# Two-layer embedding field-interaction network with a three-layer MLP head

A Trainium2 kernel in raw Bass, and a series of changes to it. Each change is traced through the code, then its result is given.

The kernel gathers 40 embeddings of width 32 for each of 512 examples, in 32 chunks of 16 examples, through `rows` and a DRAM scratch into two halves of `x3`. Each of 16 bodies runs 28 steps (the last one 24, without the closing layer 0): layer 1 of an even chunk around layer 0 of the next odd chunk, then layer 1 of that odd chunk around layer 0 of the next even one. In a step the tensor queue spreads selected fields into one of two `spread` slots and VectorE multiplies them by `x3` or `h`. Steps marked V or P are split into `zh` and `zl` for three f32r matmuls per tile, while N steps go through `zn` as plain fp32; both sum into `acc0` or `acc1`. Counting semaphores and each queue's own order sequence the work, and as the Trainium skill's TensorE page states that matmuls complete in program order, the increment on a step's last matmul covers the whole step.

## The inputs

The reference program's inputs, by name, type and shape:

~~~text
dense_ctx: float32 [512, 16]
ids: int32 [512, 40]
tbl_0: float32 [1250, 32]
tbl_1: float32 [1000, 32]
tbl_2: float32 [1250, 32]
tbl_3: float32 [12500, 32]
tbl_4: float32 [1000, 32]
tbl_5: float32 [12500, 32]
tbl_6: float32 [125000, 32]
tbl_7: float32 [12500, 32]
tbl_8: float32 [125000, 32]
tbl_9: float32 [12500, 32]
tbl_10: float32 [12500, 32]
tbl_11: float32 [125000, 32]
tbl_12: float32 [1000, 32]
tbl_13: float32 [1250, 32]
tbl_14: float32 [12500, 32]
tbl_15: float32 [12500, 32]
tbl_16: float32 [1000, 32]
tbl_17: float32 [1000, 32]
tbl_18: float32 [1250, 32]
tbl_19: float32 [1000, 32]
tbl_20: float32 [125000, 32]
tbl_21: float32 [1250, 32]
tbl_22: float32 [12500, 32]
tbl_23: float32 [12500, 32]
tbl_24: float32 [12500, 32]
tbl_25: float32 [1250, 32]
tbl_26: float32 [12500, 32]
tbl_27: float32 [1000, 32]
tbl_28: float32 [1000, 32]
tbl_29: float32 [125000, 32]
tbl_30: float32 [1000, 32]
tbl_31: float32 [125000, 32]
tbl_32: float32 [1250, 32]
tbl_33: float32 [12500, 32]
tbl_34: float32 [12500, 32]
tbl_35: float32 [1250, 32]
tbl_36: float32 [1250, 32]
tbl_37: float32 [12500, 32]
tbl_38: float32 [12500, 32]
tbl_39: float32 [1000, 32]
W_top1: float32 [208, 512]
b_top1: float32 [512]
W_top2: float32 [512, 256]
b_top2: float32 [256]
W_top3: float32 [256, 1]
L0_rec_W0: float32 [40, 40, 128]
L0_rec_b0: float32 [128]
L0_rec_W1: float32 [40, 64, 128]
L0_rec_b1: float32 [128]
~~~

## The kernel

This version passes the check below.

~~~python
import concourse.bass as bass
import numpy as np
from concourse import mybir
from contextlib import ExitStack
B, F, D = 512, 40, 32
S0, S1 = 128, 128
HALF = S0 // 2
DENSE, N1, N2 = 16, 512, 256
CB = 16
COLS = CB * D
CHUNKS = B // CB
ROWS = CB * F
GATHERS = ROWS // 128
FG = 128 // CB
K0 = 3 * F
T0 = (F // 2 + 1) // 3
T1 = F // 2
SPLIT = 2 * F
L0_STEPS, L1_STEPS = (T0 + 1) // 2, T1 // 2
L0_AT = 5
PER_CHUNK = L0_STEPS + L1_STEPS
BODY = 2 * PER_CHUNK
BODIES = CHUNKS // 2
PRE = L0_STEPS
LEAD = 4
NR = 2
NZ = 4
NH = 7
WHO = "VPVPNPVPVPNPVP"
RELU0_AT = 12
RELU1_AT = 4
SUM0_AT, SUM1_AT = 1, 6
SPLIT_HIGH_AT, SPLIT_AT = 9, 11
TAKE_AT = 1
def kind_of(k):
    q, r = divmod(k, PER_CHUNK)
    if L0_AT <= r < L0_AT + L0_STEPS:
        return 0, 1 - q, r - L0_AT
    return 1, q, r if r < L0_AT else r - L0_STEPS
def tiles_of(layer, s):
    count = T0 if layer == 0 else T1
    return [t for t in (2 * s, 2 * s + 1) if t < count]
def who(k):
    return WHO[k % PER_CHUNK]
NATIVES = [k for k in range(BODY) if who(k) == "N"]
def build(nc, idx_in, base_in, table, sel0_in, sel1_in, w0a_in, w0b_in, w1_in, b0_in, b1_in, neg_in,
          dense_in, wt1_in, bt1_in, wt2_in, bt2_in, wt3_in, out):
    f32, f32r, i32, u32 = mybir.dt.float32, mybir.dt.float32r, mybir.dt.int32, mybir.dt.uint32
    ALU, ACT, AX = mybir.AluOpType, mybir.ActivationFunctionType, mybir.AxisListType
    scratch = nc.dram_tensor("gathered_rows", [CHUNKS * GATHERS * 128, D], f32, kind="Internal").ap()
    ctx = ExitStack()
    with ctx:
        def sb(name, shape, dt=f32):
            return ctx.enter_context(nc.sbuf_tensor(name, shape, dt))
        def sem(name):
            return ctx.enter_context(nc.semaphore(name))
        idx_raw = sb("idx_raw", [128, CHUNKS * GATHERS], i32)
        idx_base = sb("idx_base", [128, CHUNKS * GATHERS], i32)
        idx = sb("idx", [128, CHUNKS * GATHERS], i32)
        idx_slot = sb("idx_slot", [128, 2, GATHERS], i32)
        rows = sb("rows", [128, 2, GATHERS * D])
        x3 = sb("x3", [K0, 2, COLS])
        x_high = sb("x_high", [SPLIT, COLS], f32r)
        xs = sb("xs", [SPLIT, 2, COLS], f32r)
        neg = sb("neg", [SPLIT, 1])
        raw0 = sb("raw0", [K0, T0 * S0])
        raw0b = sb("raw0b", [K0, T0 * S0])
        raw1 = sb("raw1", [128, T1 * S1])
        w0h, w0l = sb("w0h", [K0, T0, S0], f32r), sb("w0l", [K0, T0, S0], f32r)
        w1h, w1l = sb("w1h", [128, T1, S1], f32r), sb("w1l", [128, T1, S1], f32r)
        sel_raw = sb("sel_raw", [SPLIT, T1 * 128])
        sel0_raw = sb("sel0_raw", [SPLIT, T0 * K0])
        sel0 = sb("sel0", [SPLIT, T0, K0], f32r)
        sel1 = sb("sel1", [SPLIT, T1, 128], f32r)
        b0, b1 = sb("b0", [128, 1]), sb("b1", [128, 1])
        wt1 = sb("wt1", [128, 2, N1])
        wt2 = sb("wt2", [128, N1 // 128, N2])
        wt3 = sb("wt3", [128, N2 // 128])
        bt1, bt2 = sb("bt1", [128, N1 // 128]), sb("bt2", [128, N2 // 128])
        z = sb("z", [128, NZ, 2, COLS])
        zn = sb("zn", [128, len(NATIVES), 2, COLS])
        zh = sb("zh", [128, NH, 2, COLS], f32r)
        zl = sb("zl", [128, NH, 2, COLS], f32r)
        h = sb("h", [128, 2, COLS])
        direct0 = sb("direct0", [128, COLS])
        direct1 = sb("direct1", [128, COLS])
        feat = sb("feat", [128, 2, B])
        a1 = sb("a1", [128, N1 // 128, B])
        a2 = sb("a2", [128, N2 // 128, B])
        y = sb("y", [1, B])
        spread = ctx.enter_context(nc.psum_tensor("spread", [128, NR, 2, COLS], f32))
        acc0 = ctx.enter_context(nc.psum_tensor("acc0", [128, COLS], f32))
        acc1 = ctx.enter_context(nc.psum_tensor("acc1", [128, 2, COLS], f32))
        idx_loaded, idx_ready, idx_copied = sem("idx_loaded"), sem("idx_ready"), sem("idx_copied")
        gathered = [sem("gathered_even"), sem("gathered_odd")]
        stored = [sem("stored_even"), sem("stored_odd")]
        x3_loaded = [sem("x3_loaded_even"), sem("x3_loaded_odd")]
        sel_loaded, w0_loaded, w1_loaded, top_loaded = (
            sem("sel_loaded"), sem("w0_loaded"), sem("w1_loaded"), sem("top_loaded"))
        small_loaded = sem("small_loaded")
        sel0_ready, sel1_ready = sem("sel0_ready"), sem("sel1_ready")
        w0_sum, w0_high, w0_ready = sem("w0_sum"), sem("w0_high"), sem("w0_ready")
        w1_high, w1_ready = sem("w1_high"), sem("w1_ready")
        feat_clear = sem("feat_clear")
        high_done, xs_done = sem("high_done"), sem("xs_done")
        spread_done, mul_done, round_done = sem("spread_done"), sem("mul_done"), sem("round_done")
        low_vector, low_pool = sem("low_vector"), sem("low_pool")
        main_done = sem("main_done")
        h_done, direct0_done, direct1_done = sem("h_done"), sem("direct0_done"), sem("direct1_done")
        sum0_done, sum1_done = sem("sum0_done"), sem("sum1_done")
        top_mm, top_act, y_stored = sem("top_mm"), sem("top_act"), sem("y_stored")
        def steps(it, k):
            return BODY * it + (PRE + k + 1)
        def count(it, k, names):
            def upto(n):
                return sum(who(j) in names for j in range(n))
            return upto(BODY) * it + (upto(BODY + k + 1) - upto(BODY - PRE))
        def need(eng, s, value):
            if not isinstance(value, int) or value > 0:
                eng.wait_ge(s, value)
        def need_low(eng, it, k):
            eng.wait_ge(low_pool if who(k) == "P" else low_vector, count(it, k, who(k)))
        def product(k, p, n):
            if who(k) == "N":
                return zn[0:p, NATIVES.index(k % BODY), 0:n, :]
            return z[0:p, slot(k, NZ), 0:n, :]
        def slot(k, n):
            return (PRE + k) % n
        def pair(ap, p, n):
            return ap[0:p, 0:n, :]
        def spread_x(it, k, kind=None):
            layer, q, s = kind or kind_of(k)
            cit = it + 1 if (k >= PER_CHUNK and layer == 0 and kind is None) else it
            tiles = tiles_of(layer, s)
            if s == 0 and layer == 0:
                nc.tensor.wait_ge(xs_done, 2 * cit + (q + 1))
            need(nc.tensor, mul_done, steps(it, k - NR))
            for n, t in enumerate(tiles):
                m = K0 if layer == 0 else 128
                sel = sel0 if layer == 0 else sel1
                mm = nc.tensor.matmul(spread[0:m, slot(k, NR), n, :], sel[:, t, :], xs[:, q, :],
                                      start=True, stop=True)
            mm.then_inc(spread_done, 1)
        def multiply(it, k, kind=None):
            layer, q, s = kind or kind_of(k)
            cit = it + 1 if (k >= PER_CHUNK and layer == 0 and kind is None) else it
            n, p = len(tiles_of(layer, s)), K0 if layer == 0 else 128
            if layer == 1 and s == 0:
                nc.vector.wait_ge(h_done, 2 * (2 * cit + q + 1))
            if who(k) == "N":
                need(nc.vector, main_done, steps(it, k - BODY))
            else:
                last = k - NZ
                while who(last) == "N":
                    last -= NZ
                if last >= -PRE or not isinstance(it, int) or it > 0:
                    need_low(nc.vector, it, last)
            nc.vector.wait_ge(spread_done, steps(it, k))
            same = (x3 if layer == 0 else h)[0:p, q, :].unsqueeze(1).broadcast_to([p, n, COLS])
            nc.vector.tensor_tensor(product(k, p, n), spread[0:p, slot(k, NR), 0:n, :], same,
                                    ALU.mult).then_inc(mul_done, 1)
        def round_high(it, k, kind=None):
            layer, q, s = kind or kind_of(k)
            n, p = len(tiles_of(layer, s)), K0 if layer == 0 else 128
            if who(k) == "N":
                return
            need(nc.scalar, main_done, steps(it, k - NH))
            nc.scalar.wait_ge(mul_done, steps(it, k))
            nc.scalar.activation(zh[0:p, slot(k, NH), 0:n, :], product(k, p, n),
                                 ACT.Copy).then_inc(round_done, 1)
        def subtract(eng, it, k, kind=None):
            layer, q, s = kind or kind_of(k)
            n, p = len(tiles_of(layer, s)), K0 if layer == 0 else 128
            need(eng, main_done, steps(it, k - NH))
            eng.wait_ge(round_done, count(it, k, "VP"))
            eng.tensor_tensor(zl[0:p, slot(k, NH), 0:n, :], product(k, p, n),
                              zh[0:p, slot(k, NH), 0:n, :].bitcast(f32),
                              ALU.subtract).then_inc(low_pool if who(k) == "P" else low_vector, 1)
        def contract(it, k, kind=None):
            layer, q, s = kind or kind_of(k)
            cit = it + 1 if (k >= PER_CHUNK and layer == 0 and kind is None) else it
            tiles = tiles_of(layer, s)
            p, wh, wl = (K0, w0h, w0l) if layer == 0 else (128, w1h, w1l)
            acc = acc0[:, :] if layer == 0 else acc1[:, q, :]
            if s == 0:
                if layer == 0:
                    need(nc.tensor, direct0_done, 2 * cit + q)
                else:
                    need(nc.tensor, direct1_done, 2 * cit + (q - 1))
            last = (T0 if layer == 0 else T1) - 1
            if who(k) == "N":
                nc.tensor.wait_ge(mul_done, steps(it, k))
                w = raw0 if layer == 0 else raw1
                for n, t in enumerate(tiles):
                    mm = nc.tensor.matmul(acc, w[:, t * S0:(t + 1) * S0], product(k, p, 2)[:, n, :],
                                          start=(t == 0), stop=(t == last))
                mm.then_inc(main_done, 1)
                return
            need_low(nc.tensor, it, k)
            for n, t in enumerate(tiles):
                high, low = zh[0:p, slot(k, NH), n, :], zl[0:p, slot(k, NH), n, :]
                nc.tensor.matmul(acc, wh[:, t, :], high, start=(t == 0), stop=False)
                nc.tensor.matmul(acc, wh[:, t, :], low, start=False, stop=False)
                mm = nc.tensor.matmul(acc, wl[:, t, :], high, start=False, stop=(t == last))
            mm.then_inc(main_done, 1)
        def take_indices(cit, q):
            pool = nc.gpsimd
            need(pool, stored[q], 16 * cit)
            col = (cit * 2 + q) * GATHERS
            pool.tensor_copy(idx_slot[:, q, :], idx[:, bass.ds(col, GATHERS)]).then_inc(idx_copied, 1)
            pool.wait_ge(idx_copied, 2 * cit + (q + 1))
        def fetch_rows(q, g):
            nc.gpsimd.indirect_dma_start(rows[:, q, g * D:(g + 1) * D], None, table,
                                         bass.IndirectOffsetOnAxis(ap=idx_slot[:, q, g:g + 1].bitcast(u32), axis=0),
                                         ).then_inc(gathered[q], 16)
        def turn_rows(cit, q):
            sp = nc.sync
            at, rows_in, rows_out = (cit * 2 + q) * GATHERS * 128, 16 * GATHERS * (cit + 1), 16 * (cit + 1)
            chunk = scratch[bass.ds(at, GATHERS * 128), :]
            sp.wait_ge(gathered[q], rows_in)
            sp.dma_start(chunk.rearrange("(g p) d -> p g d", p=128),
                         rows[:, q, :].rearrange("p (g d) -> p g d", d=D)).then_inc(stored[q], 16)
            sp.wait_ge(stored[q], rows_out)
            for copy in range(3):
                sp.dma_start(x3[copy * F:(copy + 1) * F, q, :],
                             chunk.rearrange("(f b) d -> f (b d)", b=CB)).then_inc(x3_loaded[q], 16)
        def split_x_high(cit, q):
            nc.scalar.wait_ge(x3_loaded[q], 48 * (cit + 1))
            need(nc.scalar, xs_done, 2 * cit + q)
            nc.scalar.activation(x_high[:, :], x3[0:SPLIT, q, :], ACT.Copy).then_inc(high_done, 1)
        def split_x(cit, q, reuse=None):
            nc.vector.wait_ge(high_done, 2 * cit + (q + 1))
            if reuse is not None:
                nc.vector.wait_ge(spread_done, reuse)
            nc.vector.scalar_tensor_tensor(xs[:, q, :], x_high[:, :].bitcast(f32), neg[:, 0:1], x3[0:SPLIT, q, :],
                                           ALU.mult, ALU.add).then_inc(xs_done, 1)
        def finish_layer0(cit, q, main, h_free):
            act = nc.scalar
            act.wait_ge(main_done, main)
            if h_free is not None:
                act.wait_ge(mul_done, h_free)
            act.activation(h[0:HALF, q, :], acc0[0:HALF, :], ACT.Relu, bias=b0[0:HALF, :]).then_inc(h_done, 1)
            act.activation(h[HALF:128, q, :], acc0[0:HALF, :], ACT.Relu, bias=b0[0:HALF, :]).then_inc(h_done, 1)
            need(act, sum0_done, 2 * cit + q)
            act.activation(direct0[HALF:128, :], acc0[HALF:128, :], ACT.Relu,
                           bias=b0[HALF:128, :]).then_inc(direct0_done, 1)
        def finish_layer1(cit, q, main):
            act = nc.scalar
            act.wait_ge(main_done, main)
            need(act, sum1_done, 2 * cit + q)
            act.activation(direct1[:, :], acc1[:, q, :], ACT.Relu, bias=b1[:, :]).then_inc(direct1_done, 1)
        def sum_lanes0(cit, q):
            nc.vector.wait_ge(direct0_done, 2 * cit + (q + 1))
            nc.vector.tensor_reduce(feat[HALF:128, 0, bass.ds((cit * 2 + q) * CB, CB)],
                                    direct0[HALF:128, :].rearrange("p (b d) -> p b d", d=D),
                                    AX.X, ALU.add).then_inc(sum0_done, 1)
        def sum_lanes1(cit, q):
            nc.vector.wait_ge(direct1_done, 2 * cit + (q + 1))
            nc.vector.tensor_reduce(feat[:, 1, bass.ds((cit * 2 + q) * CB, CB)],
                                    direct1[:, :].rearrange("p (b d) -> p b d", d=D),
                                    AX.X, ALU.add).then_inc(sum1_done, 1)
        def body_kinds(last):
            if not last:
                return [kind_of(k) for k in range(BODY)]
            return [kind_of(k) for k in range(PER_CHUNK)] + [(1, 1, s) for s in range(L1_STEPS)]
        PRE_KINDS = [(0, 0, s) for s in range(L0_STEPS)]
        L0_END = L0_AT + L0_STEPS - 1
        def tensor_body(it, first=False, last=False):
            kinds = body_kinds(last)
            for k, kind in enumerate(kinds):
                ahead = k + LEAD
                if ahead < len(kinds):
                    spread_x(it, ahead, kinds[ahead] if last and ahead >= PER_CHUNK else None)
                elif not last:
                    follow(it, ahead)
                contract(it, k, kind if last and k >= PER_CHUNK else None)
        def follow(it, ahead):
            layer, q, s = kind_of(ahead - BODY)
            nc.tensor.wait_ge(mul_done, steps(it, ahead - NR))
            for n, t in enumerate(tiles_of(layer, s)):
                mm = nc.tensor.matmul(spread[:, slot(ahead, NR), n, :], sel1[:, t, :], xs[:, q, :],
                                      start=True, stop=True)
            mm.then_inc(spread_done, 1)
        def vector_body(it, first=False, last=False):
            kinds = body_kinds(last)
            for k, kind in enumerate(kinds):
                special = kind if last and k >= PER_CHUNK else None
                multiply(it, k, special)
                if who(k - 1) == "V" and not (k == 0 and first):
                    subtract(nc.vector, it, k - 1, kinds[k - 1] if k and last and k - 1 >= PER_CHUNK else
                             kind_of(BODY - 1) if k == 0 else None)
                c, r = divmod(k, PER_CHUNK)
                if r == SUM0_AT:
                    sum_lanes0(it, c)
                if r == SUM1_AT and not (first and c == 0):
                    sum_lanes1(it if c == 1 else it - 1, 1 - c)
                if r == SPLIT_AT and not last:
                    split_x(it + 1, c, steps(it, c * PER_CHUNK + PER_CHUNK - 1))
            if last:
                k = len(kinds) - 1
                if who(k) == "V":
                    subtract(nc.vector, it, k, kinds[k])
                sum_lanes1(it, 1)
        def scalar_body(it, first=False, last=False):
            kinds = body_kinds(last)
            for k, kind in enumerate(kinds):
                round_high(it, k, kind if last and k >= PER_CHUNK else None)
                c, r = divmod(k, PER_CHUNK)
                if r == RELU1_AT and not (first and c == 0):
                    finish_layer1(it if c == 1 else it - 1, 1 - c, steps(it, c * PER_CHUNK - 1))
                if r == SPLIT_HIGH_AT and not last:
                    split_x_high(it + 1, c)
                if r == RELU0_AT and not (last and c == 1):
                    free = steps(it, c * PER_CHUNK - 1) if not (first and c == 0) else None
                    finish_layer0(it if c == 0 else it + 1, 1 - c, steps(it, c * PER_CHUNK + L0_END), free)
            if last:
                finish_layer1(it, 1, steps(it, len(kinds) - 1))
        def pool_body(it, first=False, last=False):
            kinds = body_kinds(last)
            for k, kind in enumerate(kinds):
                c, r = divmod(k, PER_CHUNK)
                if r == TAKE_AT and not last:
                    take_indices(it + 1, c)
                if who(k) == "P":
                    subtract(nc.gpsimd, it, k, kind if last and k >= PER_CHUNK else None)
                if TAKE_AT <= r < TAKE_AT + GATHERS and not last:
                    fetch_rows(c, r - TAKE_AT)
        def sync_body(it, first=False, last=False):
            for c in range(2):
                turn_rows(it + 1, c)
        block = ctx.enter_context(nc.Block())
        @block.sync
        def _(sp):
            sp.dma_start(idx_raw[:, :], idx_in).then_inc(idx_loaded, 16)
            sp.dma_start(idx_base[:, :], base_in).then_inc(idx_loaded, 16)
            sp.dma_start(neg[:, :], neg_in).then_inc(small_loaded, 16)
            sp.dma_start(b0[:, :], b0_in).then_inc(small_loaded, 16)
            sp.dma_start(b1[:, :], b1_in).then_inc(small_loaded, 16)
            sp.dma_start(sel0_raw[:, :], sel0_in).then_inc(sel_loaded, 16)
            sp.dma_start(raw0[:, :], w0a_in).then_inc(w0_loaded, 16)
            sp.dma_start(raw0b[:, :], w0b_in).then_inc(w0_loaded, 16)
            turn_rows(0, 0)
            turn_rows(0, 1)
            sp.wait_ge(feat_clear, 1)
            sp.dma_start(feat[0:DENSE, 0, :], dense_in).then_inc(top_loaded, 16)
            sp.dma_start(wt1[0:DENSE, 0, :], wt1_in[S1 + HALF:S1 + HALF + DENSE, :]).then_inc(top_loaded, 16)
            sp.dma_start(wt1[HALF:128, 0, :], wt1_in[0:HALF, :]).then_inc(top_loaded, 16)
            sp.dma_start(wt1[:, 1, :], wt1_in[HALF:HALF + S1, :]).then_inc(top_loaded, 16)
            sp.dma_start(wt2[:, :, :], wt2_in.rearrange("(t p) n -> p t n", p=128)).then_inc(top_loaded, 16)
            sp.dma_start(wt3[:, :], wt3_in).then_inc(top_loaded, 16)
            sp.dma_start(bt1[:, :], bt1_in).then_inc(top_loaded, 16)
            sp.dma_start(bt2[:, :], bt2_in).then_inc(top_loaded, 16)
            sync_body(0, first=True)
            with sp.Fori(1, BODIES - 1) as it:
                sync_body(it)
            sp.wait_ge(top_act, N1 // 128 + N2 // 128 + 1)
            sp.dma_start(out, y[:, :]).then_inc(y_stored, 16)
            sp.wait_ge(y_stored, 16)
        @block.gpsimd
        def _(pool):
            pool.wait_ge(idx_loaded, 32)
            pool.tensor_tensor(idx[:, :], idx_raw[:, :], idx_base[:, :], ALU.add).then_inc(idx_ready, 1)
            pool.wait_ge(idx_ready, 1)
            for q in range(2):
                take_indices(0, q)
                for g in range(GATHERS):
                    fetch_rows(q, g)
            for s in range(PRE):
                if who(s - PRE) == "P":
                    subtract(pool, 0, s - PRE, PRE_KINDS[s])
            pool_body(0, first=True)
            with pool.Fori(1, BODIES - 1) as it:
                pool_body(it)
            pool_body(BODIES - 1, last=True)
        @block.scalar
        def _(act):
            act.dma_start(sel_raw[:, :], sel1_in).then_inc(w1_loaded, 16)
            act.dma_start(raw1[:, :], w1_in).then_inc(w1_loaded, 16)
            act.wait_ge(sel_loaded, 16)
            act.activation(sel0[:, :, :].rearrange("p t m -> p (t m)"), sel0_raw[:, :],
                           ACT.Copy).then_inc(sel0_ready, 1)
            act.wait_ge(w0_sum, 1)
            act.activation(w0h[:, :, :].rearrange("p t m -> p (t m)"), raw0[:, :],
                           ACT.Copy).then_inc(w0_high, 1)
            split_x_high(0, 0)
            act.wait_ge(w1_loaded, 32)
            act.activation(w1h[:, :, :].rearrange("p t m -> p (t m)"), raw1[:, :],
                           ACT.Copy).then_inc(w1_high, 1)
            act.activation(sel1[:, :, :].rearrange("p t m -> p (t m)"), sel_raw[:, :],
                           ACT.Copy).then_inc(sel1_ready, 1)
            split_x_high(0, 1)
            for s in range(PRE):
                round_high(0, s - PRE, PRE_KINDS[s])
            act.wait_ge(small_loaded, 48)
            finish_layer0(0, 0, steps(0, -1), None)
            scalar_body(0, first=True)
            with act.Fori(1, BODIES - 1) as it:
                scalar_body(it)
            scalar_body(BODIES - 1, last=True)
            act.wait_ge(top_loaded, 8 * 16)
            for m in range(N1 // 128):
                act.wait_ge(top_mm, m + 1)
                act.activation(a1[:, m, :], spread[:, m // 2, m % 2, :], ACT.Relu,
                               bias=bt1[:, m:m + 1]).then_inc(top_act, 1)
            for m in range(N2 // 128):
                act.wait_ge(top_mm, N1 // 128 + m + 1)
                act.activation(a2[:, m, :], acc1[:, m, :], ACT.Relu, bias=bt2[:, m:m + 1]).then_inc(top_act, 1)
            act.wait_ge(top_mm, N1 // 128 + N2 // 128 + 1)
            act.activation(y[:, :], acc0[0:1, :], ACT.Copy).then_inc(top_act, 1)
        @block.vector
        def _(dve):
            dve.memset(feat[:, :, :], 0.0)
            dve.memset(wt1[:, 0, :], 0.0).then_inc(feat_clear, 1)
            dve.wait_ge(w0_loaded, 32)
            dve.tensor_tensor(raw0[:, :], raw0[:, :], raw0b[:, :], ALU.add).then_inc(w0_sum, 1)
            dve.wait_ge(w0_high, 1)
            dve.tensor_tensor(w0l[:, :, :].rearrange("p t m -> p (t m)"), raw0[:, :],
                              w0h[:, :, :].rearrange("p t m -> p (t m)").bitcast(f32),
                              ALU.subtract).then_inc(w0_ready, 1)
            dve.wait_ge(small_loaded, 48)
            split_x(0, 0)
            dve.wait_ge(w1_high, 1)
            dve.tensor_tensor(w1l[:, :, :].rearrange("p t m -> p (t m)"), raw1[:, :],
                              w1h[:, :, :].rearrange("p t m -> p (t m)").bitcast(f32),
                              ALU.subtract).then_inc(w1_ready, 1)
            split_x(0, 1)
            for s in range(PRE):
                multiply(0, s - PRE, PRE_KINDS[s])
                if s and who(s - 1 - PRE) == "V":
                    subtract(dve, 0, s - 1 - PRE, PRE_KINDS[s - 1])
            if who(-1) == "V":
                subtract(dve, 0, -1, PRE_KINDS[-1])
            vector_body(0, first=True)
            with dve.Fori(1, BODIES - 1) as it:
                vector_body(it)
            vector_body(BODIES - 1, last=True)
        @block.tensor
        def _(pe):
            pe.wait_ge(sel0_ready, 1)
            for s in range(PRE):
                spread_x(0, s - PRE, PRE_KINDS[s])
            pe.wait_ge(w0_ready, 1)
            pe.wait_ge(sel1_ready, 1)
            for k in range(NR):
                spread_x(0, k)
            for s in range(PRE):
                contract(0, s - PRE, PRE_KINDS[s])
            for k in range(NR, LEAD):
                spread_x(0, k)
            pe.wait_ge(w1_ready, 1)
            tensor_body(0, first=True)
            with pe.Fori(1, BODIES - 1) as it:
                tensor_body(it)
            tensor_body(BODIES - 1, last=True)
            pe.wait_ge(top_loaded, 8 * 16)
            pe.wait_ge(sum0_done, CHUNKS)
            pe.wait_ge(sum1_done, CHUNKS)
            for m in range(N1 // 128):
                for t in range(2):
                    mm = pe.matmul(spread[:, m // 2, m % 2, :], wt1[:, t, m * 128:(m + 1) * 128], feat[:, t, :],
                                   start=(t == 0), stop=(t == 1))
                mm.then_inc(top_mm, 1)
            pe.wait_ge(top_act, N1 // 128)
            for m in range(N2 // 128):
                for t in range(N1 // 128):
                    mm = pe.matmul(acc1[:, m, :], wt2[:, t, m * 128:(m + 1) * 128], a1[:, t, :],
                                   start=(t == 0), stop=(t == N1 // 128 - 1))
                mm.then_inc(top_mm, 1)
            pe.wait_ge(top_act, N1 // 128 + N2 // 128)
            for t in range(N2 // 128):
                mm = pe.matmul(acc0[0:1, :], wt3[:, t:t + 1], a2[:, t, :], start=(t == 0),
                               stop=(t == N2 // 128 - 1))
            mm.then_inc(top_mm, 1)
def kernel(**inputs):
    import concourse.bacc as bacc
    from concourse.bass_utils import run_bass_kernel_spmd
    a = {k: np.asarray(v) for k, v in inputs.items()}
    tables = [a[f"tbl_{f}"] for f in range(F)]
    starts = np.concatenate([[0], np.cumsum([t.shape[0] for t in tables])])[:F].astype(np.int32)
    ids = a["ids"].reshape(CHUNKS, CB, GATHERS, FG).transpose(3, 1, 0, 2).reshape(128, CHUNKS * GATHERS)
    base = np.broadcast_to(starts.reshape(1, 1, GATHERS, FG), (CHUNKS, CB, GATHERS, FG))
    base = base.transpose(3, 1, 0, 2).reshape(128, CHUNKS * GATHERS)
    dist = np.arange(3 * T0)
    rot = (np.arange(F)[None, :] + dist[:, None]) % F
    field0 = rot.reshape(T0 * K0)
    field1 = np.repeat(np.arange(F), HALF)
    hot = lambda f: np.tile((f[None, :] == np.arange(F)[:, None]), (2, 1)).astype(np.float32)
    w0 = a["L0_rec_W0"]
    i = np.arange(F)[None, :].repeat(3 * T0, 0)
    w0a = w0[i, rot]
    w0b = w0[rot, i].copy()
    w0b[0] = 0
    w0b[F // 2] = 0
    tiled = lambda w: w.reshape(T0, K0, S0).transpose(1, 0, 2).reshape(K0, T0 * S0)
    w1 = a["L0_rec_W1"].reshape(T1, 128, S1).transpose(1, 0, 2).reshape(128, T1 * S1)
    arrays = {
        "idx": ids, "idx_base": base, "table": np.concatenate(tables, 0),
        "sel0": hot(field0), "sel1": hot(field1), "w0a": tiled(w0a), "w0b": tiled(w0b), "w1": w1,
        "b0": a["L0_rec_b0"].reshape(S0, 1), "b1": a["L0_rec_b1"].reshape(S1, 1),
        "neg": np.repeat(np.float32([0, -1]), F).reshape(SPLIT, 1),
        "dense_t": a["dense_ctx"].T, "w_top1": a["W_top1"], "b_top1": a["b_top1"].reshape(-1, 128).T,
        "w_top2": a["W_top2"], "b_top2": a["b_top2"].reshape(-1, 128).T,
        "w_top3": a["W_top3"].reshape(-1, 128).T,
    }
    nc = bacc.Bacc("TRN2", target_bir_lowering=False, num_devices=1)
    args = []
    for name, value in arrays.items():
        arrays[name] = value = np.ascontiguousarray(value)
        args.append(nc.dram_tensor(f"{name}_dram", value.shape, mybir.dt.from_np(value.dtype), kind="ExternalInput").ap())
    out = nc.dram_tensor("y_out", (1, B), mybir.dt.float32, kind="ExternalOutput").ap()
    build(nc, *args, out)
    result = run_bass_kernel_spmd(nc, [{f"{n}_dram": v for n, v in arrays.items()}], core_ids=[0])
    return result.results[0]["y_out"].reshape(B, 1)
~~~

## The check

Each version is built for the chip and then run in the instruction-level simulator with its race detector on. The run must end, and the outputs must be finite and agree with the reference within bounds. A version can fail by a data race (a PSUM bank conflict among them), a semaphore race, a deadlock, NaN or inf, wrong values, a read of memory that it has not written, or a refusal by the build. The simulator fills memory that was never written with NaN and refuses most reads of bytes that still belong to an earlier tile.

## Change 1, to the kernel above

~~~diff
--- before.py
+++ after.py
@@ -17,7 +17,7 @@
 T1 = F // 2
 SPLIT = 2 * F
 L0_STEPS, L1_STEPS = (T0 + 1) // 2, T1 // 2
-L0_AT = 5
+L0_AT = 4
 PER_CHUNK = L0_STEPS + L1_STEPS
 BODY = 2 * PER_CHUNK
 BODIES = CHUNKS // 2
~~~

The change moves the four layer 0 steps of each half body one step earlier, so the native step at position 4 becomes the first layer 0 step. Two things are to be checked: whether every step that `follow` spreads is still a layer 1 step, and whether `contract` restarts `acc0` from `zn` and `raw0` only after `direct0_done` shows the previous chunk was read.

With `LEAD = 4`, `follow` runs for `ahead` 28 to 31 and takes `kind_of(ahead - BODY)`, so r = 0 to 3. The test `L0_AT <= r < L0_AT + L0_STEPS` now selects r = 4 to 7. All four followed steps are therefore layer 1 with q = 0, which is what `sel1[:, t, :]` serves. Step 4 is spread by `spread_x` at k = 0, with `sel0` and the `xs_done` wait.

Steps 4 and 18 (18 in every body but the last) are native layer 0 steps with s = 0, and `start=(t == 0)` restarts `acc0`. Before it, `contract` awaits `direct0_done` at `2 * cit + q`: 2·it + 1 at step 4 and 2·it + 2 at step 18. `finish_layer0` adds one per chunk, on its third activation, so these counts name the preceding chunk. Its two earlier reads raise `h_done`, awaited by multiply 0 or 14; the tensor queue has already awaited `mul_done` for step 6 or 20.

`L0_END` is 7, so `finish_layer0` awaits contraction 7 or 21, both queued ahead of the restart. `zn` is covered by `mul_done`, and `raw0` by `w0_ready`.

Verdict: it passes the check.

Result: the version passed the check.

## Change 2, to the kernel above

~~~diff
--- before.py
+++ after.py
@@ -22,7 +22,7 @@
 BODY = 2 * PER_CHUNK
 BODIES = CHUNKS // 2
 PRE = L0_STEPS
-LEAD = 4
+LEAD = 5
 NR = 2
 NZ = 4
 NH = 7
~~~

The change makes the tensor queue issue each spread five steps ahead of its contraction instead of four, with two `spread` slots as before. Two things are to be checked: whether the `mul_done` count awaited before each spread can be reached without a contraction queued behind it, and whether the extra step given to `follow` needs `sel1` and an already written `xs`.

The spread of step k + 5 stands before contraction k and awaits `mul_done` for step k + 3. That multiply needs its `z` slot, last used at step k − 1 or earlier, whose subtraction awaits contraction k − 8 or an earlier one; a native multiply awaits contraction k − 25 instead. Ahead of it on the vector queue, subtraction k + 1 awaits contraction k − 6. Multiply 14, awaited at k = 11, needs `h_done`, and `finish_layer0` awaits contraction 8. `split_x` at position 11 precedes multiply 12, awaited at k = 9; it needs the spread of step 13, issued before contraction 8. `sum_lanes1` at position 6 precedes multiply 7, awaited at k = 4, and leads back to contraction −1. Each of these contractions is below k, so no circle closes.

`follow` now covers `ahead` 28 to 32, so `kind_of(0)` to `kind_of(4)`. `L0_AT = 5` leaves all five in layer 1, q = 0, matching `sel1`. They read `xs[:, 0, :]`; earlier in the same body the spread of step 19 awaited `xs_done` at 2·it + 3, the increment of that half's `split_x`.

Verdict: it passes the check.

Result: the version passed the check.

## Change 3, to the kernel above

~~~diff
--- before.py
+++ after.py
@@ -26,12 +26,14 @@
 NR = 2
 NZ = 4
 NH = 7
-WHO = "VPVPNPVPVPNPVP"
+WHO = "PVPVNPVPVPNPVP"
 RELU0_AT = 12
 RELU1_AT = 4
-SUM0_AT, SUM1_AT = 1, 6
-SPLIT_HIGH_AT, SPLIT_AT = 9, 11
-TAKE_AT = 1
+SUM0_AT = 1
+SUM1_AT = 6
+SPLIT_HIGH_AT = 9
+SPLIT_AT = 11
+TAKE_AT = 0
 def kind_of(k):
     q, r = divmod(k, PER_CHUNK)
     if L0_AT <= r < L0_AT + L0_STEPS:
~~~

The change reorders the first four letters of `WHO`, swapping vector and pool subtractions, and starts the index copy and row gathers one step earlier. Two things are to be checked: whether the `low_vector` or `low_pool` count awaited in `multiply` covers the last reader of the `z` slot, and whether the earlier gathers let `turn_rows` reload `x3` only after its readers finish.

Steps 0 to 3 now read P, V, P, V, and `z` has four slots. `multiply` goes back four steps, skips N, and picks the semaphore by `who(last)`. Multiply 5 reuses step 1, a V step: `low_vector` must reach 10·it + 2, the subtractions of −2 and 1, and the vector queue issues subtraction 1 after multiply 2. Multiply 8 skips native step 4 and reuses step 0, a P step: `low_pool` must reach 14·it + 3, for −3, −1 and 0. Each subtraction waits for `round_done` first, so its increment covers both readers of the slot.

With `TAKE_AT = 0`, pool positions 0 and 14 copy indices once `stored[q]` frees `rows`, then run their P subtraction, then issue the first gather. That subtraction awaits `round_done` for step 0 or 14, and that rounding awaited `mul_done` for the same step. The count includes the layer 0 multiplies of steps 19–22 of the previous body (the prologue's, for body 0), or 5–8 of this one, the last readers of that `x3` half; both split operations precede their spreads through `xs_done`. `turn_rows` needs `gathered[q]` at 80·(cit + 1), so all five later gathers.

Verdict: it passes the check.

Result: the version passed the check.

## Change 4, on top of change 3

~~~diff
--- before.py
+++ after.py
@@ -17,22 +17,22 @@
 T1 = F // 2
 SPLIT = 2 * F
 L0_STEPS, L1_STEPS = (T0 + 1) // 2, T1 // 2
-L0_AT = 5
+L0_AT = 4
 PER_CHUNK = L0_STEPS + L1_STEPS
 BODY = 2 * PER_CHUNK
 BODIES = CHUNKS // 2
 PRE = L0_STEPS
-LEAD = 4
+LEAD = 5
 NR = 2
 NZ = 4
 NH = 7
-WHO = "PVPVNPVPVPNPVP"
+WHO = "PVPVNPVPVPVPNP"
 RELU0_AT = 12
-RELU1_AT = 4
+RELU1_AT = 3
 SUM0_AT = 1
 SUM1_AT = 6
-SPLIT_HIGH_AT = 9
-SPLIT_AT = 11
+SPLIT_HIGH_AT = 11
+SPLIT_AT = 13
 TAKE_AT = 0
 def kind_of(k):
     q, r = divmod(k, PER_CHUNK)
~~~

The change moves layer 0 one step earlier, lengthens the spread lead to five, moves a native step, and shifts the `RELU1_AT`, `SPLIT_HIGH_AT` and `SPLIT_AT` positions. Two things are to be checked: whether `split_x` can raise `xs_done` before the tensor queue's layer 0 wait blocks what it needs, and whether every step that `follow` spreads is a layer 1 step.

`split_x` stands at position 13, behind multiply 13, and needs the spread of step 13, issued before contraction 8. It also needs `high_done` from scalar position 11, where `round_high` awaits contraction 4. Multiply 13 awaits the pool subtraction of step 9, which awaits contraction 2. The layer 0 wait for `xs_done` at 2·it + 3 belongs to step 18, before contraction 13, so everything needed is queued ahead and the wait is met.

`LEAD = 5` makes `follow` run for `ahead` 28 to 32. At 32 it takes `kind_of(4)`, and with `L0_AT = 4` that is `(0, 1, 0)`: layer 0, tiles 0 and 1. `follow` uses `layer` to pick the tiles but not the selector, and multiplies by `sel1[:, t, :]`, whose first two tiles select fields 0 to 3, 64 columns each. `sel0` would select field (i + dist) % 40.

Multiply 4 of the next body pairs these fields with `x3[0:120, 1, :]`, and `contract` weights them with `raw0`. The skipped `xs_done` wait is harmless: the awaited multiply 30 follows `split_x` at 27 on VectorE's strict FIFO queue. Body 0 uses `spread_x`, so chunks 3, 5, … 31 receive finite but wrong layer 0 sums.

Verdict: it gives wrong values.

Result: the version gave wrong values.

~~~text
output 0 (512, 1): relative error 1.516e-01 (under 2e-2 is asked for); farthest at (379, 0): 3.3232603073120117 for 8.667702674865723
~~~
